# A change to a kernel

A Trainium2 kernel in Tile for eight cores. Each change is traced through the code before it is run; then its result is given, and at the end why.

## The inputs

From the reference program:

~~~python
kernel_name = 'mk_audio_tower_d1_tok_audfeat512_r4_7a1646'
~~~

The reference program's inputs, by name, type and shape, before any split over the cores:

~~~text
x: bfloat16 [16, 750, 64]
L0_tok_kernel: bfloat16 [9, 64, 128]
L0_tok_bias: bfloat16 [128]
L0_attn_Wqkv: bfloat16 [128, 384]
L0_attn_bqkv: bfloat16 [384]
L0_attn_Wout: bfloat16 [128, 128]
L0_attn_bout: bfloat16 [128]
L0_attn_ln_gamma: bfloat16 [128]
L0_attn_ln_beta: bfloat16 [128]
L0_attn_decay_logits: bfloat16 [8]
L0_ffn_W_router: bfloat16 [128, 32]
L0_ffn_b_router: bfloat16 [32]
L0_ffn_W_up: bfloat16 [8, 128, 341]
L0_ffn_b_up: bfloat16 [8, 341]
L0_ffn_W_down: bfloat16 [32, 341, 128]
L0_ffn_b_down: bfloat16 [32, 128]
~~~

## The kernel

This version passes the check below. Parts that the changes do not touch are left out, as marked.

~~~python
import numpy as np
import concourse.bass as bass
import concourse.tile as tile
from concourse import mybir
from concourse.kernels.custom_comms import mesh
F32 = mybir.dt.float32
F16 = mybir.dt.float16
BF = mybir.dt.bfloat16
I32 = mybir.dt.int32
U32 = mybir.dt.uint32
ALU = mybir.AluOpType
ACT = mybir.ActivationFunctionType
AX = mybir.AxisListType
GROUPS = [list(range(8))]
NT = 12
TOPK = 371
NROW = 11872
RND = 8
LAM_HALF = 1.0 / (1.0 + 1e-7)
FCH = ((0, 114), (114, 114), (228, 113))
def input_shard_spec():
    full = ("core_a", "core_b", "hbm")
    return {
        "x": (full, None, None),
        "L0_ffn_W_up": (full, None, None),
        "L0_ffn_b_up": (full, None),
        "L0_ffn_W_down": (full, None, None),
        "L0_ffn_b_down": (full, None),
    }
def bcast_rows(ap, n):
    return ap.partition_broadcast(n)
def kernel(tc: tile.TileContext, ins: dict, outs: list) -> None:
    nc = tc.nc
    V, S, G, T, Y = nc.vector, nc.scalar, nc.gpsimd, nc.tensor, nc.sync
    out = outs[0]
    import ml_dtypes
    eye = np.eye(128, dtype=np.float32)
    pp = np.arange(128)
    band = np.zeros((128, 4, 128), np.float32)
    for t in range(128):
        for k in range(9):
            for b, off in ((0, 0), (1, 110)):
                r = t + k + off
                band[r % 128, 2 * b + r // 128 if r < 256 else 0, t] = 1.0
    band3 = np.zeros((128, 1, 128), np.float32)
    for t in range(128):
        for k in range(9):
            r = t + k + 110
            if r >= 256:
                band3[r - 256, 0, t] = 1.0
    for t in range(128):
        for k in range(9):
            r = t + k + 110
            if r >= 256:
                band[r % 128, 0, t] = 1.0 if (t <= r % 128 <= t + 8) else 0.0
    band = np.concatenate([band, band3], axis=1)
    cols = {}
    def pack(parts, dt):
        w = sum(v.shape[1] for v in parts.values())
        arr = np.zeros((128, w), np.float32)
        o = 0
        for k_, v in parts.items():
            arr[:, o : o + v.shape[1]] = v
            cols[k_] = (o, o + v.shape[1])
            o += v.shape[1]
        return arr.astype(dt)
    slot3 = np.arange(3)[None, :] * 128 + pp[:, None]
    ke = (pp // 16) % 4
    kk = pp // 64
    offs_np = np.concatenate(
        [(2 * np.arange(4)[None, :] + kk[:, None] + 1) * 8.0 ** -(r_ + 1) for r_ in range(RND)], axis=1
    )
    one = np.ones((128, 1))
# ... lines 74 to 80 stand in the diff
            "vm1": np.where(pp[:, None] >= 102, -1.0, 0.0),
            "islot1": slot3 + 1,
            "keep3": slot3 < TOPK,
# ... lines 84 to 90 stand in the diff
    )
    carry_np = np.ones((1, 4, 96))
    carry_np[:, :, 0] = 0
    cf16 = pack(
        {
            "eye16": eye,
            "causal": pp[:, None] <= pp[None, :],
            "su16": pp[:, None] < pp[None, :],
            "iota384": one * np.arange(384)[None, :],
            "iota_c": one * np.arange(96)[None, :],
            "carry": one * carry_np.reshape(1, 384),
        },
        np.float16,
    )
    same = ke[:, None] == ke[None, :]
    cbf = pack(
        {
# ... lines 108 to 116 stand in the diff
    tab_d = nc.dram_tensor("tab_d", [128 * 96, 128], F16)
    ytab_d = nc.dram_tensor("ytab_d", [NROW + 128, 128], BF)
    h2_d = nc.dram_tensor("h2_d", [1484, 128], F16)
    import contextlib
# ... lines 121 to 404 stand in the diff
            PT[:].rearrange("p r e i -> p r (e i)"),
            Pg[:].rearrange("p g i -> p (g i)"),
            "R p (S f) -> S p R f",
            replica_groups=GROUPS,
            stream="x",
        )
        mesh.tile_mesh_allgather_device(
            tc,
            tab_d[:, :].rearrange("(p r i) f -> p r (i f)", p=128, r=8),
            xf[:].rearrange("p i f -> p (i f)"),
            "R p f -> S p R f",
            replica_groups=GROUPS,
            stream="x",
        )
        PE_ = cp.tile([128, 4, 8, NT], F32, name="PE_")
        CC = cp.tile([128, 2, 4, 16], F32, name="CC")
        rest = cp.tile([128, 4, 96], F32, name="rest")
        V.tensor_copy(PE_[:].rearrange("p e r i -> p r e i"), PT[:])
        PEv = PE_[:].rearrange("p e r i -> p e (r i)")
        for e in range(4):
            V.max(out=CC[:, 0, e, 0:8], in_=PEv[:, e, :])
        for e in range(4):
            V.match_replace(out=rest[:, e, :], in_to_replace=CC[:, 0, e, 0:8], in_values=PEv[:, e, :], imm_value=-1.0)
        for e in range(4):
            V.max(out=CC[:, 0, e, 8:16], in_=rest[:, e, :])
        V.tensor_copy(CC[:, 1, :, :], CC[:, 0, :, :])
        pE = ps([128, 128])
        T.transpose(pE[:], CC[:].rearrange("p k e j -> p (k e j)"), eye32)
        ET = cp.tile([128, 128], F32, name="ET")
        S.copy(ET[:], pE[:])
        base = wk.tile([128, 1], F32, name="base")
        V.memset(base[:], 0.0)
        thr = wk.tile([128, 4], F32, name="thr")
        V.tensor_copy(thr[:], offs[:, 0:4])
        for rd in range(RND):
            cnt = wk.tile([128, 4], BF, name="cnt")
            for q in range(4):
                junk = wk.tile([128, 128], BF, name="junk", bufs=4)
                V.tensor_scalar(junk[:], ET[:], thr[:, q : q + 1], None, ALU.is_ge, ALU.add, accum_out=cnt[:, q : q + 1])
            p = ps([128, 8])
            T.matmul(p[:, 0:4], sel0, cnt[:], start=True, stop=True)
            T.matmul(p[:, 4:8], sel1, cnt[:], start=True, stop=True)
            if rd < RND - 1:
                ob = wk.tile([128, 4], F32, name="ob")
                V.tensor_scalar(ob[:], offs[:, 4 * rd + 4 : 4 * rd + 8], base[:], None, ALU.add)
            acc = wk.tile([128, 1], F32, name="acc")
            j8 = wk.tile([128, 8], F32, name="j8")
            step = 8.0 ** -(rd + 1)
            V.tensor_scalar(j8[:], p[:], TOPK - 0.5, None, ALU.is_ge, ALU.add, accum_out=acc[:])
            if rd < RND - 1:
                thr = wk.tile([128, 4], F32, name="thr")
                V.scalar_tensor_tensor(thr[:], acc[:].to_broadcast([128, 4]), step, ob[:], ALU.mult, ALU.add)
            base2 = wk.tile([128, 1], F32, name="base")
            V.scalar_tensor_tensor(base2[:], acc[:], step, base[:], ALU.mult, ALU.add)
            base = base2
        be = wk.tile([128, 4], F32, name="be")
        V.tensor_scalar(be[:], esel, base[:], None, ALU.mult)
        pth = ps([128, 4])
        T.matmul(pth[:], ones128[:], be[:], start=True, stop=True)
        th4 = cp.tile([128, 4], F32, name="th4")
        V.tensor_copy(th4[:], pth[:])
        sel = cp.tile([128, 4, 96], F16, name="sel")
        V.tensor_tensor(sel[:], PEv, bc_last(th4[:], 96), ALU.is_ge)
        cum = cp.tile([128, 4, 96], F16, name="cum")
        V.tensor_tensor_scan(cum[:].rearrange("p e c -> p (e c)"), carry, sel[:].rearrange("p e c -> p (e c)"), 0.0, ALU.mult, ALU.add)
        nsel = cp.tile([128, 4], F16, name="nsel")
        V.tensor_copy(nsel[:], cum[:, :, 95])
        pof = ps([128, 4])
        T.matmul(pof[:], su16, nsel[:], start=True, stop=True)
# ... lines 474 to 476 left out
        V.tensor_tensor(end[:], off[:], nsel[:], ALU.add)
        fld = cp.tile([128, 4, 194], F16, name="fld")
        V.tensor_tensor(fld[:, :, 0:96], cum[:], sel[:], ALU.mult)
        S.copy(fld[:, :, 96:192], PEv)
        V.tensor_copy(fld[:, :, 192], off[:])
        V.tensor_copy(fld[:, :, 193], pcol.to_broadcast([128, 4]))
# ... lines 483 to 488 left out
        for e in range(4):
            oh0 = wk.tile([128, 384], F16, name="oh0")
            V.tensor_scalar(oh0[:], iota384, off[:, e : e + 1], None, ALU.is_ge)
            oh = wk.tile([128, 384], F16, name="oh")
            V.scalar_tensor_tensor(oh[:], iota384, end[:, e : e + 1], oh0[:], ALU.is_lt, ALU.mult)
            pr = pp2.tile([128, 3, 256], F32, name="pr", tag="pr")
            for j in range(3):
                T.matmul(pr[:, j, 0:194], oh[:, 128 * j : 128 * j + 128], fld[:, e, :], start=True, stop=True)
            js = wk.tile([128, 3], F32, name="js")
            V.scalar_tensor_tensor(js[:], islot1, 0.0, pr[:, :, 192], ALU.add, ALU.subtract)
            mt = wk.tile([128, 3, 96], F16, name="mt")
            V.tensor_tensor(mt[:], pr[:, :, 0:96], bc_last(js[:], 96), ALU.is_equal)
            mc = wk.tile([128, 3, 96], F16, name="mc")
            V.tensor_tensor(mc[:], mt[:], bc_mid(iota_c, 3), ALU.mult)
            V.tensor_reduce(c3[:, e, :], mc[:], AX.X, ALU.add)
            V.tensor_copy(p3[:, e, :], pr[:, :, 193])
            V.scalar_tensor_tensor(gidx[:, e, :], p3[:, e, :], 96.0, c3[:, e, :], ALU.mult, ALU.add)
            for j in range(3):
                G.indirect_dma_start(
# ... lines 508 to 510 left out
                    in_offset=bass.IndirectOffsetOnAxis(ap=gidx[:, e, j : j + 1], axis=0),
                )
            mw = wk.tile([128, 3, 96], F32, name="mw")
            V.tensor_tensor(mw[:], pr[:, :, 96:192], mt[:], ALU.mult)
            V.tensor_reduce(w3[:, e, :], mw[:], AX.X, ALU.add)
# ... lines 516 to 519 left out
        V.tensor_scalar(qi[:], c3[:], -2.5, 1.0 / 6, ALU.add, ALU.mult)
        V.tensor_copy(qf[:], qi[:])
        V.scalar_tensor_tensor(yx[:], c3[:], 128.0, p3[:], ALU.mult, ALU.add)
        V.scalar_tensor_tensor(yx[:], qf[:], -26.0, yx[:], ALU.mult, ALU.add)
        V.tensor_tensor(yx[:], yx[:], bc_mid(keep3, 4), ALU.mult)
        V.tensor_tensor(yidx[:], yx[:], bc_mid(junk3, 4), ALU.add)
        eo = cp.tile([128, 4, 3, 128], BF, name="eo")
        prev = []
        for e in range(4):
            pt = ps([128, 3, 128], F16)
            xgT = wk.tile([128, 384], F16, name="xgT")
            for j in range(3):
                T.transpose(pt[:, j, :], Xg[:, e, j, :], eye16)
            V.tensor_copy(xgT[:], pt[:].rearrange("p a b -> p (a b)"))
            for j, (f0, fn) in enumerate(FCH):
                p = ps([128, 384])
                T.matmul(p[0:fn, :], Wup[:, f0 : f0 + fn], xgT[:], start=True, stop=True)
                S.activation(aT[0:fn, e, j, :], p[0:fn, :], ACT.Silu, bias=bup[0:fn, j : j + 1])
            p = ps([128, 3, 128])
            for i in range(3):
                for j in range(3):
                    T.matmul(p[:, i, :], aT[:, e, j, 128 * i : 128 * i + 128], Wd[:, j, e, :], start=(j == 0), stop=(j == 2))
            V.tensor_tensor(eo[:, e, :, :], p[:], bc_last(w3[:, e, :], 128), ALU.mult)
            cur = []
            for i in range(3):
                d = G.indirect_dma_start(
                    out=ytab_d[:, :],
                    out_offset=bass.IndirectOffsetOnAxis(ap=yidx[:, e, i : i + 1], axis=0),
                    in_=eo[:, e, i, :],
                    in_offset=None,
                    compute_op=ALU.add,
                )
                for o in cur:
                    tc.declare_no_dep(d.ins, o.ins, reason="rows of one expert are distinct")
                cur.append(d)
        yr = cp.tile([128, 8, 1484], BF, name="yr")
        mesh.tile_mesh_alltoall_device(
            tc,
            yr[:],
            ytab_d[0:NROW].flatten().rearrange("(s p e) -> p s e", s=8, p=128),
            "R p S e -> S p R e",
            replica_groups=GROUPS,
        )
        fin = cp.tile([128, 1484], BF, name="fin")
        for a0, an in ((0, 512), (512, 512), (1024, 460)):
            p = ps([128, 512])
            T.matmul(p[:, 0:an], eye16, h2f[:, a0 : a0 + an], start=True, stop=False)
            for r in range(8):
                T.matmul(p[:, 0:an], eyeb, yr[:, r, a0 : a0 + an], start=False, stop=(r == 7))
            S.copy(fin[:, a0 : a0 + an], p[:, 0:an])
        allo = cp.tile([128, 8, 1484], BF, name="allo")
        mesh.tile_mesh_allgather_device(tc, allo[:], fin[:], "R p f -> S p R f", replica_groups=GROUPS)
        of = out[:, :, :].flatten().rearrange("(r p e) -> p r e", r=8, p=128)
        for q in range(4):
            (Y if q % 2 else S).dma_start(out=of[:, 2 * q : 2 * q + 2, :], in_=allo[:, 2 * q : 2 * q + 2, :])
~~~

## The check

Each version is built for the chip and then run in the instruction-level simulator with its race detector on. The run must end, and the outputs must be finite and agree with the reference within bounds. A version can fail by a data race, a semaphore race, a deadlock, NaN or inf, wrong values, a read of memory that it has not written, or a refusal by the build. The simulator fills memory that was never written with NaN and refuses most reads of bytes that still belong to an earlier tile. Tile gives a tile its slot at its first write; tiles of one tag take their slots in the order in which the code first writes them, while other ready work may be reordered; a deadlock over slots is found when the kernel is built.

## Change 1, to the kernel above

~~~diff
--- before.py
+++ after.py
@@ -74,7 +74,6 @@
     hm = (pp[:, None] // 16 == np.arange(8)[None, :]).astype(np.float32)
     cf32 = pack(
         {
-            "band": band.reshape(128, 640),
             "eye32": eye,
             "iexp": one * (pp[None, :] - 63.0),
             "pcol": pp[:, None],
@@ -84,7 +83,7 @@
             "junk3": np.where(slot3 < TOPK, 0, NROW + pp[:, None]),
             "offs": offs_np,
             "esel": (ke[:, None] == np.arange(4)[None, :]) * (pp[:, None] % 16 == 0) * (kk[:, None] == 0),
-            "hm32": hm,
+            "parity": (pp[:, None] // 16 % 2 == np.arange(2)[None, :]),
             "blkm32": np.repeat(hm, 17, axis=1),
         },
         np.float32,
@@ -108,9 +107,11 @@
             "eyeb": eye,
             "sel0": same * (kk[:, None] == 0),
             "sel1": same * (kk[:, None] == 1),
+            "negm": np.where(pp[:, None] <= pp[None, :], 0.0, -1e30),
         },
         ml_dtypes.bfloat16,
     )
+    band_d = nc.inline_tensor(band.reshape(128, 640).astype(np.float32), name="band_d")
     cf32_d = nc.inline_tensor(cf32, name="cf32_d")
     cf16_d = nc.inline_tensor(cf16, name="cf16_d")
     cbf_d = nc.inline_tensor(cbf, name="cbf_d")
@@ -121,284 +122,350 @@
     with contextlib.ExitStack() as es:
         cp = es.enter_context(tc.sbuf_pool(name="consts", bufs=1))
         wk = es.enter_context(tc.sbuf_pool(name="work", bufs=2))
-        pp_ = es.enter_context(tc.psum_pool(name="psum", bufs=4))
-        pp2 = es.enter_context(tc.psum_pool(name="psum2", bufs=2))
-        def ps(shape, dt=F32):
-            return pp_.tile(shape, dt, name="ps", tag="ps")
         C32 = cp.tile([128, cf32.shape[1]], F32, name="C32")
         C16 = cp.tile([128, cf16.shape[1]], F16, name="C16")
         CB = cp.tile([128, cbf.shape[1]], BF, name="CB")
-        S.dma_start(out=CB[:], in_=cbf_d[:, :])
         def cst(t, k_):
             return t[:, cols[k_][0] : cols[k_][1]]
         eye16, causal, su16, iota384, iota_c, carry = (
             cst(C16, k_) for k_ in ("eye16", "causal", "su16", "iota384", "iota_c", "carry")
         )
-        eyeb, sel0, sel1 = (cst(CB, k_) for k_ in ("eyeb", "sel0", "sel1"))
-        eye32, iexp, pcol, vm1, islot1, keep3, junk3, offs, esel, hm32, blkm32 = (
+        eyeb, sel0, sel1, negm = (cst(CB, k_) for k_ in ("eyeb", "sel0", "sel1", "negm"))
+        eye32, iexp, pcol, vm1, islot1, keep3, junk3, offs, esel, parity, blkm32 = (
             cst(C32, k_)
-            for k_ in ("eye32", "iexp", "pcol", "vm1", "islot1", "keep3", "junk3", "offs", "esel", "hm32", "blkm32")
+            for k_ in ("eye32", "iexp", "pcol", "vm1", "islot1", "keep3", "junk3", "offs", "esel", "parity", "blkm32")
         )
-        x = ins["x"]
-        x2 = cp.tile([128, 12, 128], BF, name="x2")
-        V.memset(x2[64:128, 11, :], 0.0)
-        xa = x[:, :, :].flatten()
-        xt = xa.tensor
-        Y.dma_start(out=x2[:, 0:11, :], in_=bass.AP(xt, 0, [[64, 128], [8192, 11], [1, 128]]))
-        Y.dma_start(out=x2[0:91, 11, :], in_=bass.AP(xt, 11 * 8192, [[64, 91], [1, 128]]))
-        Y.dma_start(out=x2[91:92, 11, 0:64], in_=bass.AP(xt, 1499 * 64, [[64, 1], [1, 64]]))
-        Wc = cp.tile([128, 5, 128], BF, name="Wc")
-        kf = ins["L0_tok_kernel"][:, :, :].rearrange("k c f -> (k c) f")
-        S.dma_start(out=Wc[:, 0:4, :], in_=kf[0:512].rearrange("(j p) f -> p j f", p=128))
-        S.dma_start(out=Wc[0:64, 4, :], in_=kf[512:576])
-        Y.dma_start(out=C32[:], in_=cf32_d[:, :])
-        Y.dma_start(out=C16[:], in_=cf16_d[:, :])
-        btok = cp.tile([128, 128], BF, name="btok")
-        S.dma_start(out=btok[:], in_=bcast_rows(ins["L0_tok_bias"][:], 128))
-        Wqkv = cp.tile([128, 384], BF, name="Wqkv")
-        S.dma_start(out=Wqkv[:], in_=ins["L0_attn_Wqkv"][:, :])
-        bq2 = cp.tile([2, 384], BF, name="bq2")
-        V.memset(bq2[:], 1.0)
-        S.dma_start(out=bq2[0:1, :], in_=ins["L0_attn_bqkv"][:].unsqueeze(0))
-        Wout = cp.tile([128, 128], BF, name="Wout")
-        Y.dma_start(out=Wout[:], in_=ins["L0_attn_Wout"][:, :])
-        bout = cp.tile([1, 128], BF, name="bout")
-        Y.dma_start(out=bout[:], in_=ins["L0_attn_bout"][:].unsqueeze(0))
-        gam = cp.tile([128, 128], BF, name="gam")
-        bet = cp.tile([128, 128], BF, name="bet")
-        Y.dma_start(out=gam[:], in_=bcast_rows(ins["L0_attn_ln_gamma"][:], 128))
-        Y.dma_start(out=bet[:], in_=bcast_rows(ins["L0_attn_ln_beta"][:], 128))
-        lgb = cp.tile([128, 1], BF, name="lgb")
-        Y.dma_start(out=lgb[:], in_=bass.AP(ins["L0_attn_decay_logits"][:].tensor, 0, [[1, 8], [0, 16], [1, 1]]))
-        Wr = cp.tile([128, 32], BF, name="Wr")
-        Y.dma_start(out=Wr[:], in_=ins["L0_ffn_W_router"][:, :])
-        br = cp.tile([128, 32], BF, name="br")
-        Y.dma_start(out=br[:], in_=bcast_rows(ins["L0_ffn_b_router"][:], 128))
-        onesr = cp.tile([2, 512], BF, name="onesr")
-        V.memset(onesr[:], 1.0)
-        ones128 = cp.tile([128, 128], F32, name="ones128")
-        V.memset(ones128[:], 1.0)
-        neg1 = cp.tile([128, 1], F32, name="neg1")
-        V.memset(neg1[:], -1.0)
-        one1 = cp.tile([128, 1], F32, name="one1")
-        V.memset(one1[:], 1.0)
-        c128 = cp.tile([128, 1], F32, name="c128")
-        V.memset(c128[:], 128.0)
-        lnl = cp.tile([128, 1], F32, name="lnl")
-        nln = cp.tile([128, 1], F32, name="nln")
-        S.activation(lnl[:], lgb[:], ACT.Exp, scale=-1.0)
-        S.activation(nln[:], lnl[:], ACT.Ln, bias=one1[:])
-        V.tensor_scalar(lnl[:], nln[:], -1.0, None, ALU.mult)
-        qd = cp.tile([128, 128], F32, name="qd")
-        kd = cp.tile([128, 128], F32, name="kd")
-        S.activation(qd[:], iexp, ACT.Exp, scale=lnl[:])
-        S.activation(kd[:], iexp, ACT.Exp, scale=nln[:])
-        l128 = cp.tile([128, 1], F32, name="l128")
-        S.activation(l128[:], c128[:], ACT.Exp, scale=lnl[:])
-        x2T = cp.tile([128, 1536], BF, name="x2T")
-        for h in range(2):
-            p = ps([128, 768], BF)
-            for j in range(6):
-                T.transpose(p[:, 128 * j : 128 * j + 128], x2[:, 6 * h + j, :], eyeb)
-            S.copy(x2T[:, 768 * h : 768 * h + 768], p[:])
-        xsq = wk.tile([128, 12, 64], F32, name="xsq")
-        V.tensor_tensor(xsq[:], x2[:, :, 0:64], x2[:, :, 0:64], ALU.mult)
-        rsq = cp.tile([128, 13], F32, name="rsq")
-        V.memset(rsq[:, 12:13], 0.0)
-        V.tensor_reduce(rsq[:, 0:12], xsq[:], AX.X, ALU.add)
-        wps = ps([128, 12])
-        bd = lambda j: C32[:, 128 * j : 128 * j + 128]
-        T.matmul(wps[:, 0:6], bd(0), rsq[:, 0:6], start=True, stop=False)
-        T.matmul(wps[:, 0:6], bd(1), rsq[:, 1:7], start=False, stop=True)
-        T.matmul(wps[:, 6:12], bd(2), rsq[:, 5:11], start=True, stop=False)
-        T.matmul(wps[:, 6:12], bd(3), rsq[:, 6:12], start=False, stop=False)
-        T.matmul(wps[:, 6:12], bd(4), rsq[:, 7:13], start=False, stop=True)
-        wsq = cp.tile([128, 12], F32, name="wsq")
-        half = cp.tile([128, 12], F32, name="half")
-        nhalf = cp.tile([128, 12], F32, name="nhalf")
-        V.memset(half[:], 0.5)
-        V.memset(nhalf[:], -0.5)
-        V.tensor_scalar(wsq[:], wps[:], 0.0, None, ALU.max)
-        scl = cp.tile([128, 12], F32, name="scl")
-        G.tensor_tensor(scl[:], wsq[:], half[:], op=ALU.pow)
-        V.tensor_scalar(scl[:], scl[:], 1e-7, None, ALU.add)
-        V.reciprocal(scl[:], scl[:])
-        V.tensor_scalar(scl[:], scl[:], 1.0, LAM_HALF, ALU.min, ALU.mult)
-        def bc_mid(ap, n):
-            return ap.unsqueeze(1).to_broadcast([ap.shape[0], n, ap.shape[1]])
-        def bc_last(ap, n):
-            return ap.unsqueeze(len(ap.shape)).to_broadcast(list(ap.shape) + [n])
-        def rstd_of(mv, n, name):
-            r = wk.tile([128, n], F32, name=name)
-            V.tensor_scalar(r[:], mv[:, :, 1], 1e-5, None, ALU.add)
-            G.tensor_tensor(r[:], r[:], nhalf[:, 0:n], op=ALU.pow)
-            return r
-        h = cp.tile([128, NT, 128], F16, name="h")
-        z = cp.tile([128, NT, 128], F16, name="z")
-        zT = cp.tile([128, 1536], F16, name="zT")
-        for q in range(3):
-            p = ps([128, 4, 128])
-            for i4 in range(4):
-                i = 4 * q + i4
-                o = 750 * (i // 6) + 128 * (i % 6)
-                for j in range(4):
-                    T.matmul(p[:, i4, :], x2T[:, o + 2 * j : o + 2 * j + 128], Wc[:, j, :], start=(j == 0), stop=False)
-                T.matmul(p[:, i4, :], x2T[0:64, o + 8 : o + 136], Wc[0:64, 4, :], start=False, stop=True)
-                S.activation(h[:, i, :], p[:, i4, :], ACT.Tanh, scale=scl[:, i : i + 1])
-            hs = h[:, 4 * q : 4 * q + 4, :]
-            V.tensor_tensor(hs, hs, bc_mid(btok[:], 4), ALU.add)
-            V.tensor_scalar(hs, hs, 0.0, None, ALU.max)
-            mv = wk.tile([128, 4, 2], F32, name="mv1")
-            for i4 in range(4):
-                st = wk.tile([128, 6], F32, name="st1")
-                V.bn_stats(st[:], h[:, 4 * q + i4, :])
-                V.bn_aggr(mv[:, i4, :], st[:])
-            r = rstd_of(mv, 4, "r1")
-            pt = ps([128, 512], F16)
-            for i4 in range(4):
-                i = 4 * q + i4
-                V.tensor_scalar(z[:, i, :], h[:, i, :], mv[:, i4, 0:1], r[:, i4 : i4 + 1], ALU.subtract, ALU.mult)
-                T.transpose(pt[:, 128 * i4 : 128 * i4 + 128], z[:, i, :], eye16)
-            S.copy(zT[:, 512 * q : 512 * q + 512], pt[:])
-        Wup = cp.tile([128, 341], BF, name="Wup")
-        Y.dma_start(out=Wup[:], in_=ins["L0_ffn_W_up"][0, :, :])
-        bup16 = cp.tile([114, 3], BF, name="bup16")
-        bup = cp.tile([114, 3], F32, name="bup")
-        G.memset(bup16[:], 0.0)
-        for j, (f0, fn) in enumerate(FCH):
-            Y.dma_start(out=bup16[0:fn, j : j + 1], in_=ins["L0_ffn_b_up"][0, f0 : f0 + fn].unsqueeze(1))
-        G.tensor_copy(bup[:], bup16[:])
-        Wd = cp.tile([114, 3, 4, 128], BF, name="Wd")
-        for j, (f0, fn) in enumerate(FCH):
-            Y.dma_start(out=Wd[0:fn, j, :, :], in_=ins["L0_ffn_W_down"][:, f0 : f0 + fn, :].rearrange("e f h -> f e h"))
-        Y.dma_start(out=Wd[113:114, 2, :, :], in_=ins["L0_ffn_b_down"][:, :].unsqueeze(0))
-        zero = cp.tile([128, 1500], BF, name="zero")
-        G.memset(zero[:], 0.0)
-        Y.dma_start(out=ytab_d[:, :].flatten().rearrange("(p q e) -> p q e", p=128, q=8), in_=zero[:].unsqueeze(1).to_broadcast([128, 8, 1500]))
-        aT = cp.tile([114, 4, 3, 384], F16, name="aT")
-        G.memset(aT[:, :, 2, :], 1.0)
-        qT = cp.tile([128, NT, 128], F16, name="qT")
-        kT = cp.tile([128, NT, 128], F16, name="kT")
-        vx = cp.tile([128, NT, 8, 17], F16, name="vx")
-        G.memset(vx[:], 1.0 / 64)
-        for q in range(3):
-            for w, (dst, tab) in enumerate(((qT, qd), (kT, kd))):
-                p = ps([128, 4, 128])
-                T.matmul(p[:], Wqkv[:, 128 * w : 128 * w + 128], zT[:, 512 * q : 512 * q + 512], start=True, stop=False)
-                T.matmul(p[:], bq2[:, 128 * w : 128 * w + 128], onesr[:], start=False, stop=True)
-                e = wk.tile([128, 4, 128], F16, name="e")
-                S.activation(e[:], p[:], ACT.Exp, bias=neg1[:])
-                u = wk.tile([128, 4, 128], F16, name="u")
-                V.scalar_tensor_tensor(u[:], e[:], 1.0, p[:], ALU.min, ALU.max)
-                V.tensor_tensor(dst[:, 4 * q : 4 * q + 4, :], u[:], bc_mid(tab[:], 4), ALU.mult)
-            p = ps([128, 4, 128])
-            for i4 in range(4):
-                i = 4 * q + i4
-                T.matmul(p[:, i4, :], zT[:, 128 * i : 128 * i + 128], Wqkv[:, 256:384], start=True, stop=False)
-                T.matmul(p[:, i4, :], onesr[0:1, 0:128], bq2[0:1, 256:384], start=False, stop=True)
-            S.activation(
-                vx[:, 4 * q : 4 * q + 4, :, 0:16], p[:].rearrange("p i (h e) -> p i h e", h=8), ACT.Copy, scale=1.0 / 64
-            )
-        ktok = cp.tile([128, NT, 128], F16, name="ktok")
-        for q in range(3):
-            pt = ps([128, 4, 128], F16)
-            for i4 in range(4):
-                T.transpose(pt[:, i4, :], kT[:, 4 * q + i4, :], eye16)
-            S.copy(ktok[:, 4 * q : 4 * q + 4, :], pt[:])
-        qb = cp.tile([128, NT, 8, 128], F16, name="qb")
-        for hh in range(8):
-            V.tensor_scalar(qb[:, :, hh, :], qT[:], hm32[:, hh : hh + 1], None, ALU.mult)
-        A = cp.tile([128, NT, 136], F16, name="A")
-        for i in range(NT):
-            c = i % 6
-            if c == 5:
-                continue
-            p = ps([128, 136])
-            T.matmul(p[:], ktok[:, i, :], vx[:, i, :, :].rearrange("p h e -> p (h e)"), start=True, stop=True)
-            gm = wk.tile([128, 136], F16, name="gm")
-            V.scalar_tensor_tensor(gm[:] if c else A[:, i + 1, :], p[:], l128[:], blkm32, ALU.mult, ALU.mult)
-            if c:
-                V.scalar_tensor_tensor(A[:, i + 1, :], A[:, i, :], l128[:], gm[:], ALU.mult, ALU.add)
-        o16 = cp.tile([128, NT, 8, 16], F16, name="o16")
-        for q in range(4):
-            po = ps([128, 3, 8, 17])
-            for i3 in range(3):
-                i = 3 * q + i3
-                sT = wk.tile([128, 8, 128], F16, name="sT")
-                for hv in range(2):
-                    p = ps([128, 4, 128])
-                    T.matmul(p[:], kT[:, i, :], qb[:, i, 4 * hv : 4 * hv + 4, :], start=True, stop=True)
-                    V.tensor_tensor(sT[:, 4 * hv : 4 * hv + 4, :], p[:], bc_mid(causal, 4), ALU.mult)
-                inter = i % 6 > 0
-                for hh in range(8):
-                    if inter:
-                        T.matmul(po[:, i3, hh, :], qT[:, i, :], A[:, i, 17 * hh : 17 * hh + 17], start=True, stop=False)
-                    T.matmul(po[:, i3, hh, :], sT[:, hh, :], vx[:, i, hh, :], start=not inter, stop=True)
-            den = wk.tile([128, 3, 8], F32, name="den")
-            V.tensor_scalar(den[:], po[:, :, :, 16], 1e-5 * 4 / 64, None, ALU.add)
-            V.reciprocal(den[:], den[:])
-            V.tensor_tensor(o16[:, 3 * q : 3 * q + 3, :, :], po[:, :, :, 0:16], bc_last(den[:], 16), ALU.mult)
-        h2 = cp.tile([128, NT, 128], F16, name="h2")
-        hb = cp.tile([128, NT, 128], F16, name="hb")
-        xf = cp.tile([128, NT, 128], F16, name="xf")
-        for q in range(3):
-            pt = ps([128, 4, 128], F16)
-            oT = wk.tile([128, 4, 128], F16, name="oT")
-            for i4 in range(4):
-                T.transpose(pt[:, i4, :], o16[:, 4 * q + i4, :, :].rearrange("p h e -> p (h e)"), eye16)
-            S.copy(oT[:], pt[:])
-            sl = slice(4 * q, 4 * q + 4)
-            G.tensor_tensor(hb[:, sl, :], h[:, sl, :], bc_mid(bet[:], 4), op=ALU.add)
-            p = ps([128, 4, 128])
-            mv = wk.tile([128, 4, 2], F32, name="mv2")
-            for i4 in range(4):
-                T.matmul(p[:, i4, :], oT[:, i4, :], Wout[:], start=True, stop=False)
-                T.matmul(p[:, i4, :], onesr[0:1, 0:128], bout[:], start=False, stop=True)
-                st = wk.tile([128, 6], F32, name="st2")
-                V.bn_stats(st[:], p[:, i4, :])
-                V.bn_aggr(mv[:, i4, :], st[:])
-            r = rstd_of(mv, 4, "r2")
-            t1 = wk.tile([128, 4, 128], F16, name="t1")
-            for i4 in range(4):
-                V.tensor_scalar(t1[:, i4, :], p[:, i4, :], mv[:, i4, 0:1], r[:, i4 : i4 + 1], ALU.subtract, ALU.mult)
-            V.tensor_tensor(t1[:], t1[:], bc_mid(gam[:], 4), ALU.mult)
-            V.tensor_tensor(h2[:, sl, :], t1[:], hb[:, sl, :], ALU.add)
-            mv3 = wk.tile([128, 4, 2], F32, name="mv3")
-            for i4 in range(4):
-                st = wk.tile([128, 6], F32, name="st3")
-                V.bn_stats(st[:], h2[:, 4 * q + i4, :])
-                V.bn_aggr(mv3[:, i4, :], st[:])
-            r3 = rstd_of(mv3, 4, "r3")
-            for i4 in range(4):
-                i = 4 * q + i4
-                V.tensor_scalar(xf[:, i, :], h2[:, i, :], mv3[:, i4, 0:1], r3[:, i4 : i4 + 1], ALU.subtract, ALU.mult)
-        h2f = cp.tile([128, 1484], F16, name="h2f")
-        for bb in range(2):
-            hv_ = h2_d[742 * bb : 742 * bb + 742]
-            S.dma_start(out=hv_[0:640].rearrange("(c p) f -> p c f", p=128), in_=h2[:, 6 * bb : 6 * bb + 5, :])
-            S.dma_start(out=hv_[640:742], in_=h2[0:102, 6 * bb + 5, :])
-        S.dma_start(out=h2f[:], in_=h2_d[:, :].flatten().rearrange("(p e) -> p e", p=128))
-        lg = cp.tile([128, NT, 32], F32, name="lg")
-        for q in range(3):
-            pt = ps([128, 4, 128], F16)
-            xfT = wk.tile([128, 4, 128], F16, name="xfT")
-            for i4 in range(4):
-                T.transpose(pt[:, i4, :], xf[:, 4 * q + i4, :], eye16)
-            S.copy(xfT[:], pt[:])
-            p = ps([128, 4, 32])
-            for i4 in range(4):
-                T.matmul(p[:, i4, :], xfT[:, i4, :], Wr[:], start=True, stop=True)
-            V.tensor_tensor(lg[:, 4 * q : 4 * q + 4, :], p[:], bc_mid(br[:], 4), ALU.add)
-        mx = cp.tile([128, NT], F32, name="mx")
-        V.tensor_reduce(mx[:], lg[:], AX.X, ALU.max)
-        V.tensor_tensor(lg[:], lg[:], bc_last(mx[:], 32), ALU.subtract)
-        S.activation(lg[:], lg[:], ACT.Exp)
-        V.tensor_reduce(mx[:], lg[:], AX.X, ALU.add)
-        V.reciprocal(mx[:], mx[:])
-        Pg = cp.tile([128, 32, NT], F32, name="Pg")
-        V.tensor_tensor(Pg[:].rearrange("p g i -> p i g"), lg[:], bc_last(mx[:], 32), ALU.mult)
-        for i in (5, 11):
-            V.tensor_scalar(Pg[96:128, :, i], Pg[96:128, :, i], vm1[96:128, :], None, ALU.add)
+        with tc.psum_pool(name="psum1", bufs=8) as pp1:
+            def ps(shape, dt=F32):
+                return pp1.tile(shape, dt, name="ps", tag="ps")
+            def bc_mid(ap, n):
+                return ap.unsqueeze(1).to_broadcast([ap.shape[0], n, ap.shape[1]])
+            def bc_last(ap, n):
+                return ap.unsqueeze(len(ap.shape)).to_broadcast(list(ap.shape) + [n])
+            x = ins["x"]
+            x2 = cp.tile([128, 12, 128], BF, name="x2")
+            V.memset(x2[64:128, 11, :], 0.0)
+            xt = x[:, :, :].flatten().tensor
+            Y.dma_start(out=x2[:, 0:11, :], in_=bass.AP(xt, 0, [[64, 128], [8192, 11], [1, 128]]))
+            Y.dma_start(out=x2[0:91, 11, :], in_=bass.AP(xt, 11 * 8192, [[64, 91], [1, 128]]))
+            Y.dma_start(out=x2[91:92, 11, 0:64], in_=bass.AP(xt, 1499 * 64, [[64, 1], [1, 64]]))
+            lgb = cp.tile([128, 1], BF, name="lgb")
+            S.dma_start(out=CB[:], in_=cbf_d[:, :])
+            S.dma_start(out=lgb[:], in_=bass.AP(ins["L0_attn_decay_logits"][:].tensor, 0, [[1, 8], [0, 16], [1, 1]]))
+            bandt = cp.tile([128, 5, 128], F32, name="bandt")
+            Y.dma_start(out=bandt[:].rearrange("p a b -> p (a b)"), in_=band_d[:, :])
+            Wc = cp.tile([128, 5, 128], BF, name="Wc")
+            kf = ins["L0_tok_kernel"][:, :, :].rearrange("k c f -> (k c) f")
+            S.dma_start(out=Wc[:, 0:4, :], in_=kf[0:512].rearrange("(j p) f -> p j f", p=128))
+            S.dma_start(out=Wc[0:64, 4, :], in_=kf[512:576])
+            Y.dma_start(out=C32[:], in_=cf32_d[:, :])
+            btok = cp.tile([128, 128], BF, name="btok")
+            G.dma_start(out=btok[:], in_=bcast_rows(ins["L0_tok_bias"][:], 128))
+            Y.dma_start(out=C16[:], in_=cf16_d[:, :])
+            Wqkv = cp.tile([128, 384], BF, name="Wqkv")
+            Y.dma_start(out=Wqkv[:], in_=ins["L0_attn_Wqkv"][:, :])
+            bq2 = cp.tile([2, 384], BF, name="bq2")
+            G.memset(bq2[:], 1.0)
+            G.dma_start(out=bq2[0:1, :], in_=ins["L0_attn_bqkv"][:].unsqueeze(0))
+            Wob = cp.tile([128, 128], BF, name="Wob")
+            Y.dma_start(out=Wob[:], in_=ins["L0_attn_Wout"][:, :])
+            bob = cp.tile([1, 128], BF, name="bob")
+            Y.dma_start(out=bob[:], in_=ins["L0_attn_bout"][:].unsqueeze(0))
+            gam = cp.tile([128, 128], BF, name="gam")
+            bet = cp.tile([128, 128], BF, name="bet")
+            Y.dma_start(out=gam[:], in_=bcast_rows(ins["L0_attn_ln_gamma"][:], 128))
+            Y.dma_start(out=bet[:], in_=bcast_rows(ins["L0_attn_ln_beta"][:], 128))
+            Wr = cp.tile([128, 32], BF, name="Wr")
+            Y.dma_start(out=Wr[:], in_=ins["L0_ffn_W_router"][:, :])
+            br = cp.tile([128, 32], BF, name="br")
+            Y.dma_start(out=br[:], in_=bcast_rows(ins["L0_ffn_b_router"][:], 128))
+            onesb = cp.tile([2, 512], BF, name="onesb")
+            V.memset(onesb[:], 1.0)
+            ones128 = cp.tile([128, 128], F32, name="ones128")
+            G.memset(ones128[:], 1.0)
+            neg1 = cp.tile([128, 1], F32, name="neg1")
+            V.memset(neg1[:], -1.0)
+            one1 = cp.tile([128, 1], F32, name="one1")
+            V.memset(one1[:], 1.0)
+            c128 = cp.tile([128, 1], F32, name="c128")
+            V.memset(c128[:], 128.0)
+            half = cp.tile([128, 3], F32, name="half")
+            nhalf = cp.tile([128, 3], F32, name="nhalf")
+            V.memset(half[:], 0.5)
+            V.memset(nhalf[:], -0.5)
+            lnl = cp.tile([128, 1], F32, name="lnl")
+            nln = cp.tile([128, 1], F32, name="nln")
+            S.activation(lnl[:], lgb[:], ACT.Exp, scale=-1.0)
+            S.activation(nln[:], lnl[:], ACT.Ln, bias=one1[:])
+            V.tensor_scalar(lnl[:], nln[:], -1.0, None, ALU.mult)
+            qd = cp.tile([128, 128], F16, name="qd")
+            kd = cp.tile([128, 128], F16, name="kd")
+            kdp = cp.tile([128, 2, 128], F16, name="kdp")
+            l128 = cp.tile([128, 1], F32, name="l128")
+            S.activation(kd[:], iexp, ACT.Exp, scale=nln[:])
+            S.activation(qd[:], iexp, ACT.Exp, scale=lnl[:])
+            S.activation(l128[:], c128[:], ACT.Exp, scale=lnl[:])
+            for a in range(2):
+                V.tensor_scalar(kdp[:, a, :], kd[:], parity[:, a : a + 1], None, ALU.mult)
+            x2T = cp.tile([128, 1536], BF, name="x2T")
+            for hh in range(2):
+                p = ps([128, 768], BF)
+                for j in range(6):
+                    T.transpose(p[:, 128 * j : 128 * j + 128], x2[:, 6 * hh + j, :], eyeb)
+                (S.copy if hh else V.tensor_copy)(x2T[:, 768 * hh : 768 * hh + 768], p[:])
+            xsq = cp.tile([128, 12, 64], BF, name="xsq")
+            rsq = cp.tile([128, 13], F32, name="rsq")
+            V.memset(rsq[:, 12:13], 0.0)
+            V.tensor_tensor(xsq[:], x2[:, :, 0:64], x2[:, :, 0:64], ALU.mult)
+            V.tensor_reduce(rsq[:, 0:12], xsq[:], AX.X, ALU.add)
+            wps = ps([128, 12])
+            T.matmul(wps[:, 0:6], bandt[:, 0, :], rsq[:, 0:6], start=True, stop=False)
+            T.matmul(wps[:, 0:6], bandt[:, 1, :], rsq[:, 1:7], start=False, stop=True)
+            T.matmul(wps[:, 6:12], bandt[:, 2, :], rsq[:, 5:11], start=True, stop=False)
+            T.matmul(wps[:, 6:12], bandt[:, 3, :], rsq[:, 6:12], start=False, stop=False)
+            T.matmul(wps[:, 6:12], bandt[:, 4, :], rsq[:, 7:13], start=False, stop=True)
+            wsq = cp.tile([128, 12], F32, name="wsq")
+            V.tensor_scalar(wsq[:], wps[:], 0.0, None, ALU.max)
+            scl = cp.tile([128, 12], F32, name="scl")
+            GT = ((0, 3), (6, 9), (3, 6), (9, 12))
+            for t0, t1 in GT:
+                G.tensor_tensor(scl[:, t0:t1], wsq[:, t0:t1], half[:], op=ALU.pow)
+                V.tensor_scalar(scl[:, t0:t1], scl[:, t0:t1], 1e-7, None, ALU.add)
+                V.reciprocal(scl[:, t0:t1], scl[:, t0:t1])
+                V.tensor_scalar(scl[:, t0:t1], scl[:, t0:t1], 1.0, LAM_HALF, ALU.min, ALU.mult)
+            Wout = cp.tile([128, 128], F16, name="Wout")
+            bout = cp.tile([1, 128], F16, name="bout")
+            ones16 = cp.tile([1, 128], F16, name="ones16")
+            V.memset(ones16[:], 1.0)
+            for src, dst, n in ((Wob, Wout, 128), (bob, bout, 1)):
+                m = wk.tile([n, 1], F32, name="wmean")
+                V.tensor_reduce(m[:], src[:], AX.X, ALU.add)
+                V.tensor_scalar(m[:], m[:], 1.0 / 128, None, ALU.mult)
+                V.tensor_scalar(dst[:], src[:], m[:], None, ALU.subtract)
+            L = {}
+            def late():
+                Wup = cp.tile([128, 341], BF, name="Wup")
+                Y.dma_start(out=Wup[:], in_=ins["L0_ffn_W_up"][0, :, :])
+                bup16 = cp.tile([114, 3], BF, name="bup16")
+                bup = cp.tile([114, 3], F32, name="bup")
+                G.memset(bup16[:], 0.0)
+                for j, (f0, fn) in enumerate(FCH):
+                    Y.dma_start(out=bup16[0:fn, j : j + 1], in_=ins["L0_ffn_b_up"][0, f0 : f0 + fn].unsqueeze(1))
+                G.tensor_copy(bup[:], bup16[:])
+                Wd = cp.tile([114, 3, 4, 128], BF, name="Wd")
+                for j, (f0, fn) in enumerate(FCH):
+                    Y.dma_start(out=Wd[0:fn, j, :, :], in_=ins["L0_ffn_W_down"][:, f0 : f0 + fn, :].rearrange("e f h -> f e h"))
+                Y.dma_start(out=Wd[113:114, 2, :, :], in_=ins["L0_ffn_b_down"][:, :].unsqueeze(0))
+                zero = cp.tile([128, 1500], BF, name="zero")
+                G.memset(zero[:], 0.0)
+                Y.dma_start(out=ytab_d[:, :].flatten().rearrange("(p q e) -> p q e", p=128, q=8), in_=zero[:].unsqueeze(1).to_broadcast([128, 8, 1500]))
+                aT = cp.tile([114, 4, 3, 384], F16, name="aT")
+                G.memset(aT[:, :, 2, :], 1.0)
+                L.update(Wup=Wup, bup=bup, Wd=Wd, aT=aT)
+            h = cp.tile([128, NT, 128], F16, name="h")
+            z = cp.tile([128, NT, 128], F16, name="z")
+            zT = cp.tile([128, NT, 128], F16, name="zT")
+            qT = cp.tile([128, NT, 128], F16, name="qT")
+            kT = cp.tile([128, 2, NT, 128], F16, name="kT")
+            ktok = cp.tile([128, NT, 128], F16, name="ktok")
+            vx = cp.tile([128, NT, 8, 17], F16, name="vx")
+            G.memset(vx[:, :, :, 16], 1.0 / 64)
+            A = cp.tile([128, NT, 136], F16, name="A")
+            o16 = cp.tile([128, NT, 128], F16, name="o16")
+            hb = cp.tile([128, NT, 128], F16, name="hb")
+            h2 = cp.tile([128, NT, 128], F16, name="h2")
+            xf = cp.tile([128, NT, 128], F16, name="xf")
+            Pg = cp.tile([128, 32, NT], F32, name="Pg")
+            st = [dict() for _ in GT]
+            def stats(g, src, name):
+                mv = wk.tile([128, 3, 2], F32, name=name, bufs=4)
+                for i in range(3):
+                    b6 = wk.tile([128, 6], F32, name="b6", bufs=6)
+                    V.bn_stats(b6[:], src[:, GT[g][0] + i, :])
+                    V.bn_aggr(mv[:, i, :], b6[:])
+                return mv, rstd(mv[:, :, 1])
+            def rstd(var):
+                r = wk.tile([128, 3], F32, name="rstd", bufs=6)
+                V.tensor_scalar(r[:], var, 1e-5, None, ALU.add)
+                G.tensor_tensor(r[:], r[:], nhalf[:], op=ALU.pow)
+                return r
+            def s_conv(g, d):
+                p = d["p"] = ps([128, 3, 128])
+                for i in range(3):
+                    t = GT[g][0] + i
+                    o = 750 * (t // 6) + 128 * (t % 6)
+                    for j in range(4):
+                        T.matmul(p[:, i, :], x2T[:, o + 2 * j : o + 2 * j + 128], Wc[:, j, :], start=(j == 0), stop=False)
+                    T.matmul(p[:, i, :], x2T[0:64, o + 8 : o + 136], Wc[0:64, 4, :], start=False, stop=True)
+            def s_tanh(g, d):
+                for i in range(3):
+                    t = GT[g][0] + i
+                    S.activation(h[:, t, :], d["p"][:, i, :], ACT.Tanh, scale=scl[:, t : t + 1])
+            def s_relu(g, d):
+                hs = h[:, GT[g][0] : GT[g][1], :]
+                V.tensor_tensor(hs, hs, bc_mid(btok[:], 3), ALU.add)
+                V.tensor_scalar(hs, hs, 0.0, None, ALU.max)
+                d["mv"], d["r"] = stats(g, h, "mv1")
+            def s_z(g, d):
+                for i in range(3):
+                    t = GT[g][0] + i
+                    V.tensor_scalar(z[:, t, :], h[:, t, :], d["mv"][:, i, 0:1], d["r"][:, i : i + 1], ALU.subtract, ALU.mult)
+                sl = slice(*GT[g])
+                G.tensor_tensor(hb[:, sl, :], h[:, sl, :], bc_mid(bet[:], 3), op=ALU.add)
+            def tr3(g, src, dst):
+                p = ps([128, 3, 128], F16)
+                for i in range(3):
+                    T.transpose(p[:, i, :], src[:, GT[g][0] + i, :], eye16)
+                S.copy(dst, p[:])
+            def s_zt(g, d):
+                tr3(g, z, zT[:, GT[g][0] : GT[g][1], :])
+            def s_qkv(g, d):
+                sl = slice(*GT[g])
+                d["pqk"] = []
+                for w in range(2):
+                    p = ps([128, 3, 128])
+                    T.matmul(p[:], Wqkv[:, 128 * w : 128 * w + 128], zT[:, sl, :], start=True, stop=False)
+                    T.matmul(p[:], bq2[:, 128 * w : 128 * w + 128], onesb[:, 0:384], start=False, stop=True)
+                    d["pqk"].append(p)
+                p = d["pv"] = ps([128, 3, 128])
+                for i in range(3):
+                    T.matmul(p[:, i, :], zT[:, GT[g][0] + i, :], Wqkv[:, 256:384], start=True, stop=False)
+                    T.matmul(p[:, i, :], onesb[0:1, 0:128], bq2[0:1, 256:384], start=False, stop=True)
+            def s_elu(g, d):
+                sl = slice(*GT[g])
+                es_ = []
+                for w in range(2):
+                    e = wk.tile([128, 3, 128], F16, name="e", bufs=4)
+                    S.activation(e[:], d["pqk"][w][:], ACT.Exp, bias=neg1[:])
+                    es_.append(e)
+                S.activation(vx[:, sl, :, 0:16], d["pv"][:].rearrange("p i (h e) -> p i h e", h=8), ACT.Copy, scale=1.0 / 64)
+                for w in (1, 0):
+                    u = wk.tile([128, 3, 128], F16, name="u", bufs=4)
+                    V.scalar_tensor_tensor(u[:], es_[w][:], 1.0, d["pqk"][w][:], ALU.min, ALU.max)
+                    if w == 0:
+                        V.tensor_tensor(qT[:, sl, :], u[:], bc_mid(qd[:], 3), ALU.mult)
+                    else:
+                        for a in range(2):
+                            V.tensor_tensor(kT[:, a, sl, :], u[:], bc_mid(kdp[:, a, :], 3), ALU.mult)
+            def s_ktok(g, d):
+                p = ps([128, 3, 128])
+                for i in range(3):
+                    t = GT[g][0] + i
+                    for a in range(2):
+                        T.matmul(p[:, i, :], kT[:, a, t, :], eye16, start=(a == 0), stop=(a == 1))
+                S.copy(ktok[:, GT[g][0] : GT[g][1], :], p[:])
+            def s_state(g, d):
+                for t in range(*GT[g]):
+                    if t % 6 == 5:
+                        continue
+                    p = ps([128, 136])
+                    if t % 6:
+                        T.matmul(p[:], eye16, A[:, t, :], start=True, stop=False)
+                    T.matmul(p[:], ktok[:, t, :], vx[:, t, :, :].rearrange("p h e -> p (h e)"), start=not t % 6, stop=True)
+                    V.scalar_tensor_tensor(A[:, t + 1, :], p[:], l128[:], blkm32, ALU.mult, ALU.mult)
+            def s_score(i):
+                def f(g, d):
+                    t = GT[g][0] + i
+                    sT = d["sT%d" % i] = wk.tile([128, 2, 4, 128], F16, name="sT", bufs=6)
+                    for a in range(2):
+                        p = ps([128, 4, 128])
+                        onact = (2 * i + a) % 3 != 2
+                        if onact:
+                            T.matmul(p[:], eyeb, bc_mid(negm, 4), start=True, stop=False)
+                        for q in range(4):
+                            r = slice(32 * q, 32 * q + 32)
+                            T.matmul(p[:, q, :], kT[r, a, t, :], qT[r, t, :], start=not onact, stop=True)
+                        if onact:
+                            S.activation(sT[:, a, :, :], p[:], ACT.Relu)
+                        else:
+                            V.tensor_tensor(sT[:, a, :, :], p[:], bc_mid(causal, 4), ALU.mult)
+                return f
+            def s_out(g, d):
+                po = d["po"] = ps([128, 3, 8, 17])
+                for i in range(3):
+                    t = GT[g][0] + i
+                    sT = d["sT%d" % i]
+                    for hh in range(8):
+                        if t % 6:
+                            T.matmul(po[:, i, hh, :], qT[:, t, :], A[:, t, 17 * hh : 17 * hh + 17], start=True, stop=False)
+                        T.matmul(po[:, i, hh, :], sT[:, hh % 2, hh // 2, :], vx[:, t, hh, :], start=not t % 6, stop=True)
+            def s_norm(g, d):
+                po = d["po"]
+                den = wk.tile([128, 3, 8], F32, name="den")
+                V.tensor_scalar(den[:], po[:, :, :, 16], 1e-5 * 4 / 64, None, ALU.add)
+                V.reciprocal(den[:], den[:])
+                V.tensor_tensor(
+                    o16[:, GT[g][0] : GT[g][1], :].rearrange("p i (h e) -> p i h e", h=8), po[:, :, :, 0:16], bc_last(den[:], 16), ALU.mult
+                )
+            def s_proj(g, d):
+                oT = wk.tile([128, 3, 128], F16, name="oT")
+                tr3(g, o16, oT[:])
+                p = d["pp"] = ps([128, 3, 128])
+                for i in range(3):
+                    T.matmul(p[:, i, :], oT[:, i, :], Wout[:], start=True, stop=False)
+                    T.matmul(p[:, i, :], ones16[:], bout[:], start=False, stop=True)
+            def s_ln2(g, d):
+                var = wk.tile([128, 3], F32, name="var2", bufs=4)
+                for i in range(3):
+                    j = wk.tile([128, 128], F16, name="sqj", bufs=2)
+                    S.activation(j[:], d["pp"][:, i, :], ACT.Square, scale=128.0**-0.5, accum_out=var[:, i : i + 1])
+                d["r"] = rstd(var[:])
+            def s_h2(g, d):
+                sl = slice(*GT[g])
+                t1 = wk.tile([128, 3, 128], F16, name="t1")
+                for i in range(3):
+                    V.scalar_tensor_tensor(t1[:, i, :], d["pp"][:, i, :], d["r"][:, i : i + 1], gam[:], ALU.mult, ALU.mult)
+                V.tensor_tensor(h2[:, sl, :], t1[:], hb[:, sl, :], ALU.add)
+                d["mv"], d["r"] = stats(g, h2, "mv3")
+                b, c = divmod(GT[g][0], 6)
+                hv_ = h2_d[742 * b + 128 * c : 742 * b + 742]
+                n = 2 if c else 3
+                Y.dma_start(out=hv_[0 : 128 * n].rearrange("(c p) f -> p c f", p=128), in_=h2[:, GT[g][0] : GT[g][0] + n, :])
+                if c:
+                    Y.dma_start(out=hv_[256:358], in_=h2[0:102, GT[g][0] + 2, :])
+            def s_xf(g, d):
+                for i in range(3):
+                    t = GT[g][0] + i
+                    V.tensor_scalar(xf[:, t, :], h2[:, t, :], d["mv"][:, i, 0:1], d["r"][:, i : i + 1], ALU.subtract, ALU.mult)
+            def s_router(g, d):
+                xfT = wk.tile([128, 3, 128], F16, name="xfT")
+                tr3(g, xf, xfT[:])
+                p = d["pl"] = ps([128, 3, 32])
+                for i in range(3):
+                    T.matmul(p[:, i, :], xfT[:, i, :], Wr[:], start=True, stop=True)
+            def s_soft(g, d):
+                lg = wk.tile([128, 3, 32], F32, name="lg", bufs=4)
+                mx = wk.tile([128, 3], F32, name="mx", bufs=4)
+                V.tensor_tensor(lg[:], d["pl"][:], bc_mid(br[:], 3), ALU.add)
+                V.tensor_reduce(mx[:], lg[:], AX.X, ALU.max)
+                V.tensor_tensor(lg[:], lg[:], bc_last(mx[:], 32), ALU.subtract)
+                S.activation(lg[:], lg[:], ACT.Exp)
+                d["lg"], d["mx"] = lg, mx
+            def s_prob(g, d):
+                lg, mx = d["lg"], d["mx"]
+                V.tensor_reduce(mx[:], lg[:], AX.X, ALU.add)
+                V.reciprocal(mx[:], mx[:])
+                V.tensor_tensor(Pg[:, :, GT[g][0] : GT[g][1]].rearrange("p g i -> p i g"), lg[:], bc_last(mx[:], 32), ALU.mult)
+                if g >= 2:
+                    i = GT[g][1] - 1
+                    V.tensor_scalar(Pg[96:128, :, i], Pg[96:128, :, i], vm1[96:128, :], None, ALU.add)
+            stages = [s_conv, s_tanh, s_relu, s_z, s_zt, s_qkv, s_elu, s_ktok, s_score(0), s_state, s_score(1), s_score(2),
+                      s_out, s_norm, s_proj, s_ln2, s_h2, s_xf, s_router, s_soft, s_prob]
+            SKEW = 1
+            for step in range(len(stages) + SKEW * 3):
+                for g in range(4):
+                    k = step - SKEW * g
+                    if 0 <= k < len(stages):
+                        stages[k](g, st[g])
+                if step == 6:
+                    late()
+            h2f = cp.tile([128, 1484], F16, name="h2f")
+            Y.dma_start(out=h2f[:], in_=h2_d[:, :].flatten().rearrange("(p e) -> p e", p=128))
+        pp_ = es.enter_context(tc.psum_pool(name="psum", bufs=4))
+        pp2 = es.enter_context(tc.psum_pool(name="psum2", bufs=2))
+        def ps(shape, dt=F32):
+            return pp_.tile(shape, dt, name="ps", tag="ps")
+        Wup, bup, Wd, aT = L["Wup"], L["bup"], L["Wd"], L["aT"]
         PT = cp.tile([128, 8, 4, NT], F32, name="PT")
         mesh.tile_mesh_alltoall_device(
             tc,
~~~

### Trace

1. Hunks in order.
   - `cf32`: `"band"` leaves, `"hm32"` becomes `"parity"` (two columns).
   - `cbf`: gains `"negm"`; `band_d` becomes its own inline tensor.
   - Pools: `psum1` with `bufs=8`, tag `ps`, is scoped to the first phase. `psum` (4) and `psum2` (2) open after it.
   - Loads and constants: `bandt`, `Wob`, `bob`, `onesb`, `kdp`, a centred `Wout`/`bout` in F16, `xsq` in BF, `half` and `nhalf` three wide.
   - `late()`: the FFN weights, the zeroing of `ytab_d`, and `aT`, returned through `L`.
   - Stage functions over four groups `GT`, skewed by one step. `kT` gains an axis of 2, `qb` is gone, and `sT` has 6 slots.
   - `s_score` uses 32-partition operands. `s_ln2` uses Square with `accum_out`. The `h2_d` stores move into `s_h2`.

2. Constants. `hm` is still used by `blkm32`. `C32[:, 128*j...]` was the only positional use of `band`, and `bandt[:, j, :]` replaces all five. `bandt` is written by the load of `band_d` before the `wps` matmuls read it. `parity` is true for `pp // 16 % 2 == a`, and `kdp[:, a, :]` multiplies `kd` by it. Names close.

3. PSUM space. `psum1` takes 8 slots, each a bank at most: `[128, 4, 128]` F32 is 2048 B, `[128, 3, 8, 17]` is 1632 B, and `[128, 768]` BF is 1536 B. That is 8 of 8 banks. After the `with` ends, `pr` is `[128, 3, 256]` F32 = 3072 B, two banks times 2 slots, plus 4, again 8. It fits.

4. Do the `ps` tiles deadlock? Tiles held across steps are `conv` 1, `qkv` 3, `out` 1, `proj` 1 (held for two more steps) and `router` 1. At step 6, group 0 runs `s_elu`, which reads its three tiles, before group 1 allocates three in `s_qkv`; group 2 adds one in `s_zt`. At step 16, `pp` of groups 0 and 1 are held, group 0's is read first, group 2 takes two, and group 3's `po` is read by `s_norm`. The count stays under 8, and the readers need no later PE tile. Closed.

5. Does `sT` with `bufs=6` deadlock? The first writes are g0s0 (step 8), g1s0 (9), g0s1 and g2s0 (10), then g0s2, g1s1, g3s0 (11). The seventh, g3s0, finds no free slot. Slots come back when `s_out(0)` at step 12 has read g0s0, g0s1 and g0s2. Those are written already, and `po` precedes the later `ps` tiles in code order, so `s_out(0)` does not need g3s0. Slots come from a free pool, so three releases serve g3s0, g1s2 and g2s1. Then `s_out(1)` has all its inputs and releases three for g2s2, g3s1 and g3s2. No cycle.

6. State order. `GT = ((0, 3), (6, 9), (3, 6), (9, 12))`. `s_state(0)` writes `A[1..3]`, and `s_state(2)`, two steps later, starts by reading `A[3]`. Group 1 writes `A[7..9]` and group 3 reads `A[9]`. `t % 6 == 5` skips, and `t % 6 == 0` uses `start=True` without reading `A`. `vx[..., 16]` comes from the memset and 0:16 from `s_elu`. Every read is covered.

7. Score values. For block q, partitions 32q to 32q+31 hold heads 2q and 2q+1, and `kT[r, a, t, :]` is zero outside head 2q+a. `s_out` reads `sT[:, hh % 2, hh // 2, :]`, the same head. On the ACT path `eyeb @ negm` puts -1e30 below the diagonal, the scores add to it with `start=False`, and Relu gives 0. Real scores are nonnegative because `u` is max of min(exp,1) and p. The values are right if the writes land.

8. Who writes the bank, and from where in the array?
   `p = ps([128, 4, 128])` is exactly one bank. The loop issues
   `T.matmul(p[:, q, :], kT[r, a, t, :], qT[r, t, :], start=not onact, stop=True)` with `r = slice(32 * q, 32 * q + 32)`.
   - q=0: operands at partitions 0..31, row tile 0, output bytes 0..511.
   - q=1: partitions 32..63, row tile 32, bytes 512..1023.
   - q=3: partitions 96..127, row tile 96, bytes 1536..2047.
   
   Each output spans all 128 partitions, so all four touch every quadrant of one bank. The Trainium skill, in "TensorE: Matmul & The Clock Gate", states that the row tile follows the operands' start partition and that matmuls in distinct row groups run concurrently, starting about 4 ns apart. Each here streams 128 columns, at least 53 ns, so the four overlap.

9. Does anything order those four writes? All are TensorE instructions in one queue, with no instruction of another engine between them. Disjoint columns do not help: "PSUM — Partial Sum Buffer" in the Trainium skill says different row tiles may not access one bank at once, that software must order them, and that the collision is raised at four or more fp32 columns. Here there are 128. Tile gives two TensorE instructions queue order only, which does not suffice across row tiles. In-order completion does not separate overlapping streams either.

10. Does the mask matmul protect the ACT path? `eyeb` is K=128 and comes before q=0 only; nothing stands between q=0 and q=1. In the other path, `(2 * i + a) % 3 == 2`, the four go back to back with `start=True`. Both forms are exposed: first at step 8 (g=0, i=0, a=0), in the middle at i=1, a=0 (the `V.tensor_tensor` path), and last at group 3, i=2, a=1. The replaced code issued one K=128 matmul per bank from `qb`, so no such pair existed.

11. Other short-K matmuls: `Wc[0:64, 4, :]` with K=64, `bq2` with K=2 and, against `onesb[0:1]`, K=1, `ones16` with K=1, and `aT` against `Wd` with K=114. All start at partition 0, so they share row position 0 with the full matmul before them and are not pairs of distinct row tiles of one mode.

12. Remaining places. Centring `Wout` and `bout` over their 128 outputs makes the projection mean zero, and Square scaled by 128^-0.5 sums to the variance, in F32 `var`. `s_h2` reads `d["r"]` before replacing it. Store rows: c=0 gives 384 rows; c=3 starts at 384 and gives 256, then 102, ending at 742. `g >= 2` gives i=5 and 11. GpSimd operands (`scl`, `r`, `hb`) are all SBUF. `kd` in F16 has the range its F16 product had already.

13. Weighing. Slots, names, indices and arithmetic close. The four row-tiled writes into one bank in `s_score` are unordered on every schedule, and they are met at the first score stage, before any output. The forecast is a PSUM bank conflict. The remaining doubt is whether the simulator's detector reports this kind of TensorE pair; if it did not, nothing else found would fail.

Verdict before the run: it fails with a data race (chance of passing: 14 in 100).

### Result

The version failed with a data race.

~~~text
concourse.bass_interp.WorkerRaceCondition: Worker process crashed during simulation: 1 (exit code 1), 2 (exit code 1), 3 (exit code 1), 4 (exit code 1), 5 (exit code 1), 6 (exit code 1), 7 (exit code 1), 8 (exit code 1)
Worker 1 raised bass_rust.PsumBankConflict: PSUM bank conflict (core 0): PE WRITE(ps_504) and the earlier PE WRITE(ps_504) both use PSUM bank 0, partitions 0-31, and nothing orders them: the earlier instruction is PE instruction #249 and engine PE is only synchronized with PE instructions through #207. PSUM collision: two Tensor Engine matmuls from different row tiles (stationary operands at SBUF partitions 0 and 32, tiling mode 32x128) write the same PSUM bank quadrant (partitions 0-127 and 0-127) without ordering. The PE array runs different row tiles of one tiling mode concurrently; on trn2 [cut]
Prior Instruction I-506 :  PE Matmult out=[dt.float32@ps_504_set:[[512, 128], [1, 128]]] in=[dt.float16@qT_230_set:[[1536, 32], [1, 128]], dt.float16@kT_231_set:[[3072, 32], [1, 128]]] start_tensor_calc=False stop_tensor_calc=True tile_size=(32, 128) tile_position=(0, 0) ldweights=False  layer=timed_kernel
Current Instruction I-507 :  PE Matmult out=[dt.float32@ps_504_set+128:[[512, 128], [1, 128]]] in=[dt.float16@qT_230_set+49152:[[1536, 32], [1, 128]], dt.float16@kT_231_set+98304:[[3072, 32], [1, 128]]] start_tensor_calc=False stop_tensor_calc=True tile_size=(32, 128) tile_position=(32, 0) ldweights=False  layer=timed_kernel
Prior Instruction Traceback:
File "kernel.py", line 459, in kernel
stages[k](g, st[g])
File "kernel.py", line 377, in f
T.matmul(p[:, q, :], kT[r, a, t, :], qT[r, t, :], start=not onact, stop=True)
~~~

## Trying a fix

Step 8 of the trace found this fault and step 9 the missing order: PE I-506 and I-507, at row tiles 0 and 32, write `ps_504` in bank 0 from the `s_score` loop. A repair must give each row tile its own bank; two parities share it safely from one row tile.

~~~diff
--- before.py
+++ after.py
@@ -368,16 +368,19 @@
                     t = GT[g][0] + i
                     sT = d["sT%d" % i] = wk.tile([128, 2, 4, 128], F16, name="sT", bufs=6)
+                    pq = []
+                    for q in range(4):
+                        p = ps([128, 2, 128])
+                        if (4 * i + q) % 3 != 2:
+                            T.matmul(p[:], eyeb, bc_mid(negm, 2), start=True, stop=False)
+                        pq.append(p)
                     for a in range(2):
-                        p = ps([128, 4, 128])
-                        onact = (2 * i + a) % 3 != 2
-                        if onact:
-                            T.matmul(p[:], eyeb, bc_mid(negm, 4), start=True, stop=False)
                         for q in range(4):
                             r = slice(32 * q, 32 * q + 32)
-                            T.matmul(p[:, q, :], kT[r, a, t, :], qT[r, t, :], start=not onact, stop=True)
-                        if onact:
-                            S.activation(sT[:, a, :, :], p[:], ACT.Relu)
+                            T.matmul(pq[q][:, a, :], kT[r, a, t, :], qT[r, t, :], start=(4 * i + q) % 3 == 2, stop=True)
+                    for q in range(4):
+                        if (4 * i + q) % 3 != 2:
+                            S.activation(sT[:, :, q, :], pq[q][:], ACT.Relu)
                         else:
-                            V.tensor_tensor(sT[:, a, :, :], p[:], bc_mid(causal, 4), ALU.mult)
+                            V.tensor_tensor(sT[:, :, q, :], pq[q][:], bc_mid(causal, 2), ALU.mult)
                 return f
             def s_out(g, d):
~~~

Each bank receives writes from one row tile, apart from the K=128 mask before them, which the message did not object to. Bank reuse waits for the reader. The new risk is slots: a score stage now holds four tiles. At steps 8 and 9 three `s_qkv` tiles are held too, making seven of eight; later steps hold at most six. `sT` keeps its layout. A later fault hidden by the early stop remains possible. Chance of passing: 77 in 100.

The patched version stopped with an error in the simulator.

~~~text
concourse.bass_interp.WorkerFailure: Worker process crashed during simulation: 1 (exit code 1), 2 (exit code 1), 3 (exit code 1), 4 (exit code 1), 5 (exit code 1), 6 (exit code 1), 7 (exit code 1), 8 (exit code 1)
Worker 1 raised RuntimeError: I-515: start=False matmul into ps_504 outside an open accumulation group in that PSUM bank (none started, already stopped, or the data belongs to another group): missing start=True?
(The other workers' errors are in this exception's `raised`, and on stderr.)
~~~

### A second try, on top of the first

The run shows no bank conflict: separate banks cured that fault, and one it hid now shows. Counting in code order from `ps_504` and its mask matmul gives I-511 for the score matmul `a` = 0, `q` = 0 and likely I-515 for `a` = 1, `q` = 0, the second write into `ps_504`. The mask opens one group over both parities with `start=True, stop=False`. I-511 carries `stop=True` and closes it, although it covers only its own 128 columns. I-515 then adds to the mask with `start=False` in a bank without an open group. The changed loop already had `stop=True` on all four blocks; the first patch carried it over. A masked bank needs its stop on `a == 1` alone. An unmasked bank starts a new group per parity, so each must still stop there.

~~~diff
--- before.py
+++ after.py
@@ -377,5 +377,6 @@
                         for q in range(4):
                             r = slice(32 * q, 32 * q + 32)
-                            T.matmul(pq[q][:, a, :], kT[r, a, t, :], qT[r, t, :], start=(4 * i + q) % 3 == 2, stop=True)
+                            solo = (4 * i + q) % 3 == 2
+                            T.matmul(pq[q][:, a, :], kT[r, a, t, :], qT[r, t, :], start=solo, stop=solo or a == 1)
                     for q in range(4):
                         if (4 * i + q) % 3 != 2:
~~~

The refusal named the second parity's columns, which no stop had covered, so the simulator appears to keep the group per bank; one stop at `a == 1` then closes all 256 columns. If it instead tracked stops by column, the read of parity 0 could be refused. Slots and row tiles stay as they were, since I-515 is reached. Stages after the scores have not run yet and may hide another fault. Chance of passing: 80 in 100.

The patched version passed the check.

The pass confirms that the separate banks and the later stop together clear both refusals, and that the later stages add no fault; it was not run on a chip. The patch cures the conflict and keeps the four row tiles. It gives up two evacuations per score stage for four, and up to seven of eight slots are held. "The refusal named the second parity's columns" is inexact: it named I-515 and `ps_504`; the columns came from counting. The first try's "must give each row tile its own bank" is too strict, since an explicit order between the writes would also do.

## Why change 1 failed

Queue order does not separate TensorE writes from different row tiles of one tiling mode into one bank and quadrant; the Trainium skill's PSUM page gives the rule. Before the change, one K=128 matmul from `qb` filled each score bank, so no two row tiles met there.

The simulator adds a second rule for the matmuls here: a `start=False` matmul in this kernel needs a group still open in its bank, so the stop belongs on the group's last matmul. The changed loop broke this too, since every masked block carried `stop=True`, but the conflict stopped the run first.

The first fault is real on a chip as well: that page reports error 1004 at four or more fp32 columns per matmul, and here there are 128. The second is one of bookkeeping: the page says that `last_mm` has no observable effect there.

The trace in hindsight. The forecast was right. Steps 8 and 9 decided it and hold, and the message settled step 13's doubt whether the detector reports such a TensorE pair. Step 13's belief that nothing else would fail was too wide: step 7 checked the adds onto the mask with `start=False` but not the `stop=True` beside them, which would have been refused once the conflict was gone.

Recounted: the slot order in step 5, step 10's `V.tensor_tensor` path (i=1, a=0 gives 2), and the rows 384 + 256 + 102 = 742 all hold. Step 12's "`kd` in F16 has the range its F16 product had already" was a guess, because a small `u` could hide a large `kd`. The patched version keeps that line and passes, so the simulator accepts it for these inputs.

To carry over. When a full-K matmul is split into 32-partition operand slices, list each slice's row tile against the PSUM bank and quadrants it writes: on trn2 two row tiles of one tiling mode that write the same quadrant of a bank need separate banks or an explicit order, even with disjoint columns. Then check that only the last matmul of each accumulation group in a bank carries the stop.
